# A change to a kernel

A Trainium2 kernel in raw Bass. Each change is traced through the code before it is run; then its result is given, and at the end why.

## The inputs

From the reference program:

~~~python
kernel_name = 'mk_flamingo_gated_d2_seqx_r8_8a3694'
~~~

The reference program's inputs, by name, type and shape:

~~~text
x: float32 [8, 128, 256]
ctx_2048: float32 [8, 128, 256]
mask_BxS2_bk0: bool [8, 128]
g_xattn: float32 [2]
g_ffn: float32 [2]
L0_xattn_ssm_kernel: float32 [16, 256]
L0_xattn_D: float32 [16]
L0_ffn_gate_w: float32 [64, 256]
L0_ffn_mask_up_w: float32 [8, 256, 8]
L0_ffn_gate_proj_w: float32 [8, 176, 256]
L0_ffn_up_proj_w: float32 [8, 176, 256]
L0_ffn_down_proj_w: float32 [8, 256, 176]
L0_ffn_inv_map: int32 [8, 8]
L1_ffn_w_fc: float32 [640, 256]
L1_ffn_w_proj: float32 [256, 640]
~~~

## The kernel

This version passes the check below. Parts that the changes do not touch are left out, as marked.

~~~python
import numpy as np
import concourse.bass as bass
from concourse import mybir
F32, F32R, I32, U8 = mybir.dt.float32, mybir.dt.float32r, mybir.dt.int32, mybir.dt.uint8
ALU, ACT, AXX = mybir.AluOpType, mybir.ActivationFunctionType, mybir.AxisListType.X
P = 128
B, L = 8, 256
HEADS, HD = 16, 8
Q = 4
NE, NG, GS = 64, 8, 8
NI = 176
GI = NG * NI
# ... lines 13 to 18 stand in the diff
SPAN = 11
YW = TAPS * SPAN - 3
# ... lines 21 to 49 stand in the diff
        out = [("conv", half, h), ("fold", half, h)]
        g = h // 2
        if h % 2:
# ... lines 53 to 69 left out
        step = [("toe", h)] if h < 4 else []
# ... lines 71 to 82 left out
        w_steps = w_steps[n:]
# ... lines 84 to 90 left out
    places = {}
# ... lines 92 to 94 left out
    place(HEADS_AT, [conv_head(1, k) for k in range(HEADS - len(HEADS_AT), HEADS)])
    place(ATT_AT, [[("gather", 1, HEADS // 2 - 1)], [("turn_att", 1, 0), ("turn_att", 1, 1)]])
    place(ROUTER_AT, router(1))
    place(TERNARY_AT, [[("tern_abs", "fc")], [("tern_abs", "proj")], [("tern_sum", "fc")], [("tern_sum", "proj")]] +
          [[("tern_sign", name, part)] for name in TERNARY for part in range(2)] +
          [[("turn_fc", p)] for p in range(3)] + [[("turn_proj", p)] for p in range(3)])
    place(MASK_AT, [[("mask",)]])
# ... lines 102 to 127 stand in the diff
    def use(key, bank, reads):
        uses[key] = (bank, n_use[bank], n_read[bank], reads)
# ... lines 130 to 136 stand in the diff
        if kind == "read":
            reads[kind] = len(UNITS[step[1]])
# ... lines 139 to 162 stand in the diff
NORMS = [s[1:] for s in SCHEDULE if s[0] == "stat"]
assert NORMS == [s[1:] for s in SCHEDULE if s[0] == "norm"]
def batches_of(which, k):
    return range(k * Q, (k + 1) * Q) if which in ("mix", "moe") else UNITS[k]
# ... lines 167 to 169 left out
def build(nc, x, ctx_rows, mask, g_xattn, g_ffn, kernel_rev, skip, gate_w, mask_up_w, gate_p, up_p, down_p, inv_map,
          w_fc, w_proj, out):
    at = [((nc.sbuf_base + 31) // 32) * 32]
    def region(size):
        start = at[0]
        at[0] += -(-size // 32) * 32
        assert at[0] <= nc.sbuf_usable_end, at[0] - nc.sbuf_usable_end
        return start
    def sb(name, shape, dt=F32, offset=None):
        size = int(np.prod(shape[1:])) * (1 if dt == U8 else 4)
        return nc.alloc_sbuf_tensor_at(name, shape, dt, offset=region(size) if offset is None else offset)
    x_res = sb("x_res", [P, B, L])
    ctx = sb("ctx", [P, B, L])
    ctx_ext = sb("ctx_ext", [P, 2, HEADS, 2, Q, EXT])
# ... lines 184 to 190 stand in the diff
    xt = [sb("xt0", [P, 2, 2, 512], F32R, xt_at)]
    half_m = sb("half_m", [P, 2, CW], F32R, xt_at)
# ... lines 193 to 208 stand in the diff
    xn1 = sb("xn1", [P, 2, L])
    mixer_at = at[0]
    toe = sb("toe", [P, HEADS, 256])
# ... lines 212 to 219 left out
    soft_t.append(sb("soft_t1", [P, 2, 512], F32R))
    hid_at = region(4 * JT * 4 * P)
    hid_t = sb("hid_t", [P, JT, 2, 2 * P], F32R, hid_at)
# ... lines 223 to 254 stand in the diff
    ve = sb("ve", [P, Q])
    rstd = sb("rstd", [P, Q])
    mhalf = sb("mhalf", [P, Q])
    nmax = sb("nmax", [P, Q])
# ... lines 259 to 265 stand in the diff
    valid = sb("valid", [P, 2, B])
    esum = sb("esum", [P, 2])
    rv = sb("rv", [P, 2, 2])
    banks = [nc.alloc_psum_tensor(f"bank{k}", [P, 512], F32) for k in range(8)]
    filled = [nc.alloc_semaphore(f"filled{k}") for k in range(8)]
    drained = [nc.alloc_semaphore(f"drained{k}") for k in range(8)]
    sem = nc.alloc_semaphore
    x_loaded = [sem("x_loaded0"), sem("x_loaded1")]
    ctx_loaded = [sem("ctx_loaded0"), sem("ctx_loaded1")]
    toe_loaded = [sem(f"toe_loaded{k}") for k in range(4)]
    skip_loaded = sem("skip_loaded")
    small_loaded, mask_loaded = sem("small_loaded"), sem("mask_loaded")
# ... lines 278 to 283 stand in the diff
    kv_made = sem("kv_made")
    folded, gathered = sem("folded"), sem("gathered")
    stats_done, rstd_done, normed = sem("stats_done"), sem("rstd_done"), sem("normed")
    shifted, router_exp, chosen = sem("shifted"), sem("router_exp"), sem("chosen")
    soft_shifted, soft_exp, soft_made = sem("soft_shifted"), sem("soft_exp"), sem("soft_made")
    tern_abs, tern_thr, tern_low, tern_made = sem("tern_abs"), sem("tern_thr"), sem("tern_low"), sem("tern_made")
    s_shifted, s_exp = sem("s_shifted"), sem("s_exp")
    hid_hi, hid_lo = sem("hid_hi"), sem("hid_lo")
    dve_own, pool_own = sem("dve_own"), sem("pool_own")
    stored = sem("stored")
    def psum(key):
        return banks[USES[key][0]]
    def claim(eng, key):
        bank, _, before, _ = USES[key]
        if before:
            eng.wait_ge(drained[bank], before)
    def fill(ins, key):
        ins.then_inc(filled[USES[key][0]], 1)
    def wait_filled(eng, key):
        bank, n, _, _ = USES[key]
        eng.wait_ge(filled[bank], n + 1)
    def wait_drained(eng, key, reads=None):
        bank, _, before, n = USES[key]
        eng.wait_ge(drained[bank], before + (n if reads is None else reads))
    def drain(ins, key):
        ins.then_inc(drained[USES[key][0]], 1)
# ... lines 310 to 326 left out
        if which in ("mix", "moe"):
# ... lines 328 to 331 left out
    def mixer_free(eng):
        eng.wait_ge(gathered, HEADS)
        for h in (HEADS - 2, HEADS - 1):
            wait_filled(eng, ("conv", 1, h))
        for p in range(2):
            wait_filled(eng, ("turn_att", 1, p))
    block = nc.Block()
    with block:
        @block.sync
        def _(sp):
            def rows_of(src, half):
                return src[half * Q:(half + 1) * Q].rearrange("b p l -> p b l")
            def ring_load(n):
# ... lines 345 to 348 left out
                if name[:-1] in ("gate", "up"):
# ... lines 350 to 352 left out
                    src = src[r0 * P:(r0 + n_t) * P, :].rearrange("(r p) h -> p r h", p=P)
                    dst = slot[:, 0:n_t * L].rearrange("p (r h) -> p r h", h=L)
                else:
                    kt = int(name[-1])
                    src = down_p[:, kt * P:(kt + 1) * P, :].rearrange("g h i -> h g i")
                    dst = slot[:, :].rearrange("p (g i) -> p g i", i=NI)
                sp.dma_start(dst, src).then_inc(ring_loaded[n % 3], 16)
            sp.dma_start(ctx[:, 0:Q, :], rows_of(ctx_rows, 0)).then_inc(ctx_loaded[0], 16)
            sp.dma_start(x_res[:, 0:Q, :], rows_of(x, 0)).then_inc(x_loaded[0], 16)
            sp.dma_start(skip_sb[:, :], skip.partition_broadcast(P)).then_inc(skip_loaded, 16)
            for k in range(4):
                src = bass.AP(kernel_rev.tensor, k * 4 * KPAD, [[1, P], [KPAD, 4], [1, 256]])
                sp.dma_start(toe_raw[:, 4 * k:4 * k + 4, :], src).then_inc(toe_loaded[k], 16)
# ... lines 366 to 372 stand in the diff
            for n in range(3):
                ring_load(n)
            sp.dma_start(ctx[:, Q:B, :], rows_of(ctx_rows, 1)).then_inc(ctx_loaded[1], 16)
            sp.dma_start(x_res[:, Q:B, :], rows_of(x, 1)).then_inc(x_loaded[1], 16)
            sp.dma_start(mask_words[:, :], mask.rearrange("b m -> (b m)").partition_broadcast(P)).then_inc(mask_loaded, 16)
# ... lines 378 to 384 left out
            for u, bs in enumerate(UNITS):
                wait_drained(sp, ("out", u))
                sp.dma_start(out[bs.start:bs.stop].rearrange("b p l -> p b l"),
                             x_res[:, bs.start:bs.stop, :]).then_inc(stored, 16)
            sp.wait_ge(stored, 16 * len(UNITS))
        SMALL = 16 * 6
        @block.tensor
        def _(pe):
            def split_product(dst, lhs, rhs, start, stop):
# ... lines 394 to 399 stand in the diff
                    last = pe.transpose(psum(key)[0:cols, k * rows:(k + 1) * rows], piece, ident[0:rows, 0:rows])
                fill(last, key)
            pe.wait_ge(consts_made, 2)
            for step in SCHEDULE:
# ... lines 404 to 410 stand in the diff
                    turn(step, [(ctx[:, half * Q + q, t * P:(t + 1) * P], P, P) for q in range(Q)])
                elif kind in ("turn_q", "turn_x"):
                    _, half, t = step
# ... lines 414 to 484 left out
                elif kind == "logits":
                    half = step[1]
                    wait_drained(pe, ("turn_router",))
                    for t in range(2):
                        wait_drained(pe, ("turn_x", half, t))
                    claim(pe, step)
                    for q in range(Q):
                        for kt in range(2):
                            last = split_product(psum(step)[:, q * NE:(q + 1) * NE],
                                                 lambda part: xt[half][:, kt, part, q * P:(q + 1) * P],
                                                 lambda part: router_t[:, kt, part, :], kt == 0, kt == 1)
                    fill(last, step)
# ... lines 497 to 503 stand in the diff
                    wait_drained(pe, ("turn_top", half))
                    claim(pe, step)
                    for q in range(Q):
                        last = pe.matmul(psum(step)[:, q * NE:(q + 1) * NE], top_t[half][:, q * P:(q + 1) * P], onehot[:, :],
                                         start=True, stop=True)
                    fill(last, step)
                elif kind == "turn_soft":
# ... lines 511 to 554 stand in the diff
                    claim(pe, step)
                    for k, b in enumerate(UNITS[u]):
                        half, q = divmod(b, Q)
                        for t in range(2):
                            last = pe.matmul(psum(step)[:, k * P:(k + 1) * P], qt[:, t, k * P:(k + 1) * P],
                                             ctx_ext[:, half, :, t, q, 3:3 + HD], start=t == 0, stop=t == 1)
                    fill(last, step)
                elif kind == "turn_p":
                    u = step[1]
                    pe.wait_ge(s_exp, UNITS[u].stop)
# ... lines 565 to 603 left out
        def _(act_e):
            def copy(dst, src):
                return act_e.activation(dst, src, ACT.Copy)
            for step in SCHEDULE:
# ... lines 608 to 639 left out
                elif kind == "turn_down":
# ... lines 641 to 643 left out
                    drain(copy(d_split[:, 2 * p:2 * p + n, 0, :],
                               psum(step)[:, 0:n * L].rearrange("p (r c) -> p r c", c=L)), step)
                elif kind == "mask_up":
                    _, which, c = step
# ... lines 648 to 652 left out
                    wait_filled(act_e, step)
                    for i in range(2):
                        cols = slice(i * NI, (i + 1) * NI)
# ... lines 656 to 661 stand in the diff
                    n = P * len(range(2 * p, min(2 * p + 2, JT)))
                    drain(copy(fc_t[:, :, 2 * p * P:2 * p * P + n],
                               psum(step)[:, 0:2 * n].rearrange("p (t c) -> p t c", t=2)), step)
                elif kind == "turn_proj":
# ... lines 666 to 668 left out
                    drain(copy(proj_t[:, 2 * p:2 * p + n, :],
                               psum(step)[:, 0:n * L].rearrange("p (r c) -> p r c", c=L)), step)
                elif kind == "turn_x":
                    _, half, t = step
                    if half == 0 and t == 0:
                        for w in WORDS:
                            wait_drained(act_e, ("mask_up", w, NCH - 1))
# ... lines 676 to 679 left out
                elif kind == "turn_0":
# ... lines 681 to 685 left out
                    drain(copy(qt[:, :, 0:n], psum(step)[:, 0:2 * n].rearrange("p (t n) -> p t n", t=2)), step)
                elif kind == "turn_1":
# ... lines 688 to 690 left out
                    wait_filled(act_e, step)
                    n = P * len(UNITS[u])
                    drain(copy(x1t[:, 0, :, 0:n], psum(step)[:, 0:2 * n].rearrange("p (t n) -> p t n", t=2)), step)
# ... lines 694 to 731 stand in the diff
                    for k in range(len(UNITS[u])):
                        act_e.activation(s_att[:, k, :], s_att[:, k, :], ACT.Exp, bias=nmax1[:, k:k + 1],
                                         accum_out=esum[:, k:k + 1]).then_inc(s_exp, 1)
                elif kind == "turn_p":
# ... lines 736 to 740 left out
                    drain(copy(pt[:, 0:n], psum(step)[:, 0:n]), step)
                elif kind == "hidden":
# ... lines 743 to 756 left out
                    act_e.activation(hid_t[:, j0:j0 + nj, 0, 0:rows], relu[:, n % 2, 0:nj * rows].rearrange(
                        "p (j c) -> p j c", c=rows), ACT.Square).then_inc(hid_hi, 1)
        @block.vector
        def _(dve):
            own = [0]
            def mine(ins):
                own[0] += 1
                ins.then_inc(dve_own, 1)
                dve.wait_ge(dve_own, own[0])
            def residue(dst, key, src, hi, reads=1):
                wait_drained(dve, key, reads)
                drain(dve.tensor_tensor(dst, src, hi.bitcast(F32), ALU.subtract), key)
            dve.wait_ge(consts_made, 4)
            for step in SCHEDULE:
                kind = step[0]
# ... lines 772 to 777 stand in the diff
                        last = dve.tensor_scalar(ind[:, 0, g:g + 1], pidx_f[:, 1:2], float(g), None, ALU.is_equal)
                    last.then_inc(ind_made, 1)
                    dve.wait_ge(ind_made, 1)
                    dve.tensor_scalar(ind[:, 1, :], ind[:, 0, :], pidx_f[:, 2:3], None, ALU.mult).then_inc(ind_made, 1)
# ... lines 782 to 792 stand in the diff
                    k = step[1]
                    if k == 0:
                        dve.wait_ge(skip_loaded, 16)
                    dve.wait_ge(toe_loaded[k], 16)
                    for h in range(4 * k, 4 * k + 4):
                        src = toe_raw[:, h, P:2 * P]
                        last = dve.scalar_tensor_tensor(out=toe[:, h, 0:P], in0=ident[:, :], scalar=skip_sb[:, h:h + 1],
                                                        in1=src[:, ::-1], op0=ALU.mult, op1=ALU.add)
                    last.then_inc(toe_diag, 1)
                elif kind == "stat":
                    _, which, k = step
                    rows = batches_of(which, k)
# ... lines 805 to 863 left out
                elif kind == "turn_w":
                    _, which, p = step
                    n = P * len(range(2 * p, min(2 * p + 2, TILES)))
                    cols = slice(2 * p * P, 2 * p * P + n)
# ... lines 868 to 875 left out
                elif kind == "mask_up":
                    _, which, c = step
                    k = WORDS[which] * NCH + c
                    wait_drained(dve, step, 2)
# ... lines 880 to 887 stand in the diff
                    k = TERNARY.index(step[1])
                    dve.wait_ge(tern_loaded[k], 16)
                    dve.tensor_reduce(tern[:, k, 0:1], tern_w[:, k, :], AXX, ALU.add,
                                      apply_absolute_value=True).then_inc(tern_abs, 1)
                elif kind == "tern_sum":
                    k = TERNARY.index(step[1])
                    wait_filled(dve, step)
                    drain(dve.tensor_scalar(tern[:, k, 1:2], psum(step)[:, 0:1], 1.0 / (NJ * L), 1e-5, ALU.mult, ALU.max),
# ... lines 896 to 905 left out
                elif kind == "tern_sign":
                    _, name, part = step
                    k = TERNARY.index(name)
                    w = tern_w[:, k, part * NJ:(part + 1) * NJ]
                    dve.wait_ge(tern_low, 2 * k + part + 1)
                    dve.scalar_tensor_tensor(out=w, in0=w, scalar=tern[:, k, 2:3], in1=tern_tmp[:, :], op0=ALU.is_gt,
# ... lines 912 to 921 stand in the diff
                elif kind == "turn_1":
                    n = P * len(UNITS[step[1]])
                    residue(x1t[:, 1, :, 0:n], step, psum(step)[:, 0:2 * n].rearrange("p (t n) -> p t n", t=2),
# ... lines 925 to 947 stand in the diff
                    mine(dve.tensor_tensor(v[1], v[0], rsum[:, 1, :].unsqueeze(2).broadcast_to([P, Q, NE]), ALU.mult))
                    for q in range(Q):
                        last = dve.max(top8[:, q, :], v[1][:, q, :])
                    mine(last)
# ... lines 952 to 1010 stand in the diff
                    drain(dve.scalar_tensor_tensor(out=x_res[:, b, :], in0=psum(step)[:, 0:L], scalar=tg[:, 2:3],
# ... lines 1012 to 1025 stand in the diff
                elif kind == "read":
                    u = step[1]
                    bs = UNITS[u]
                    n = len(bs)
                    dve.wait_ge(s_exp, bs.stop)
# ... lines 1031 to 1033 left out
                    for k, b in enumerate(bs):
                        drain(dve.scalar_tensor_tensor(out=x_res[:, b, :], in0=psum(step)[:, k * L:(k + 1) * L],
# ... lines 1036 to 1131 left out
~~~

## The check

Each version is built for the chip and then run in the instruction-level simulator with its race detector on. The run must end, and the outputs must be finite and agree with the reference within bounds. A version can fail by a data race, a semaphore race, a deadlock, NaN or inf, wrong values, a read of memory that it has not written, or a refusal by the build. The simulator fills memory that was never written with NaN and refuses most reads of bytes that still belong to an earlier tile. The race detector takes semaphore waits and drains, with what follows from them, as order. Queue order serves between TensorE's matmuls and transposes, except in the row-tile case below; on another engine it does not order a compute instruction's write after an earlier compute instruction's read, whatever the distance. It also counts as data races, when nothing orders them, two engines on one PSUM bank and 32-partition quadrant, reads included; two matmuls from different row tiles of one tiling mode into one bank and quadrant; and two Pool instructions in which different Q7 cores both read or both write the same 16 partitions, the cores being counted from each operand's start partition. A wait on an engine's compute instruction covers its earlier compute instructions. Most reads of SBUF or PSUM bytes last written under another tensor's name are refused, padding included.

## Change 1, to the kernel above

~~~diff
--- before.py
+++ after.py
@@ -13,6 +13,10 @@
 TILES = GI // P
 CW = 2 * NI
 NCH = GI // CW
+PAIR = 2
+BLOCKS = B // PAIR
+COLS = PAIR * P
+SLOTS = 4
 NJ = 640
 JT = NJ // P
 TAPS = 5
@@ -21,29 +25,29 @@
 EXT = 15
 KPAD = 384
 EPS = 1e-5
-DONE_TILES = [range(0, 2), range(2, 5), range(5, 8), range(8, 11)]
 WORDS = {"gate": 0, "up": 1}
 TERNARY = ["fc", "proj"]
-UNITS = [range(0, 2), range(2, 4), range(4, 6), range(6, 7), range(7, 8)]
+UNITS = [range(0, 2), range(2, 4), range(4, 6), range(6, 8)]
 RING_LOADS = ["gate0", "gate1", "gate2", "up0", "up1", "up2", "down0", "down1"]
 RING_LAST = {"gate0": ("turn_w", "gate", 1), "gate1": ("turn_w", "gate", 3), "gate2": ("turn_w", "gate", 5),
              "up0": ("turn_w", "up", 1), "up1": ("turn_w", "up", 3), "up2": ("turn_w", "up", 5),
              "down0": ("turn_down", 5), "down1": ("turn_down", 5)}
-WEIGHT_STEPS_AFTER = [0, 0, 0, 0, 1, 1, 2, 2, 1, 2, 2, 0, 1, 3, 1, 2, 1, 2, 2, 2, 2]
-HEADS_AFTER = [1, 3, 0, 1, 2, 1, 2, 2, 0]
-HEADS_AT = [1, 2, 2, 3]
-ATT_AT = [5, 6]
-ROUTER_AT = [7, 9, 11, 13, 13, 15, 16, 17, 19]
-MASK_AT = [9]
-TERNARY_AT = [11, 14, 15, 16, 19, 20, 23, 23, 24, 25, 26, 27, 29, 30]
-LAYER1_AT = [[20, 22, 24, 25, 27, 28, 31, 33, 34, 35, 36, 38],
-             [35, 37, 38, 41, 43, 44, 46, 48, 49, 50, 51, 53],
-             [49, 51, 53, 55, 56, 57, 59, 61, 63, 64, 65, 67],
-             [61, 63, 65, 66, 67, 70, 71, 72, 75, 76, 77, 79],
-             [66, 68, 70, 70, 73, 74, 76, 78, 79, 80, 82, 84]]
+WEIGHT_STEPS_AFTER = [0, 0, 0, 1, 0, 2, 0, 3, 0, 1, 2, 1, 1, 2, 1, 5, 3, 0, 0, 4, 2]
+HEADS_AFTER = [2, 2, 1, 2, 0, 1, 2, 2, 0]
+HEADS_AT = [1, 3, 3, 3]
+ATT_AT = [3, 6]
+ROUTER_AT = [7, 11, 13, 19, 19, 21, 23, 24, 37]
+MASK_AT = [2]
+TERNARY_AT = [18, 20, 21, 22, 26, 27, 29, 32, 33, 45, 51, 51, 51, 51]
+LAYER1_AT = [[35, 37, 38, 40, 44, 45, 49, 50, 53, 58, 58, 59],
+             [51, 51, 53, 54, 57, 58, 62, 62, 63, 64, 66, 68],
+             [73, 75, 79, 80, 82, 83, 86, 87, 89, 90, 94, 100],
+             [88, 88, 90, 92, 94, 94, 94, 101, 101, 104, 104, 104]]
+def pair_of(k):
+    return range(k * PAIR, (k + 1) * PAIR)
 def make_schedule():
     w_steps = [("turn_w", "gate", p) for p in range(6)] + [("turn_w", "up", p) for p in range(6)] + [("turn_router",)]
-    w_steps += [("mask_up", w, c) for w in ("gate", "up") for c in range(NCH)]
+    w_steps += [("groups",)] + [("mask_up", w, c) for w in ("gate", "up") for c in range(NCH)]
     w_steps += [("turn_down", p) for p in range(6)]
     assert sum(WEIGHT_STEPS_AFTER) == len(w_steps)
     def conv_head(half, h):
@@ -102,26 +106,26 @@
     for u, where in enumerate(LAYER1_AT):
         place(where, layer1(u))
     late = []
-    for k in range(B * NCH):
-        b, c = k // NCH, k % NCH
-        s.append(("chunk", b, c))
-        s += places.pop(2 * k, [])
-        s += late
-        s += places.pop(2 * k + 1, [])
-        late = [("turn_a", b, c)] + ([("down", b)] if c == NCH - 1 else [])
+    for n in range(BLOCKS * TILES):
+        k, r = n // TILES, n % TILES
+        s += [("spread", k, r), ("gate", k, r)]
+        s += places.pop(2 * n, [])
+        s += [("up", k, r)] + late
+        s += places.pop(2 * n + 1, [])
+        late = [("feed", k, r)] + ([("down", b) for b in pair_of(k)] if r == TILES - 1 else [])
     s += late
     for k in sorted(places):
         s += places[k]
     return s
 SCHEDULE = make_schedule()
-G0, U0, G1, U1, Y0, Y1, TR, DN = range(8)
+GA, UP, D0, D1, SP, TR, Y0, Y1 = range(8)
 def plan_psum():
-    early = [G0, U0, G1, U1, TR]
-    late = [TR, DN]
-    mixed = [Y0, Y1]
+    early = [GA, UP, D0, D1, TR]
+    late = [TR]
+    mixed = [TR, Y0, Y1]
     n_early = n_late = n_mixed = 0
     uses, n_use, n_read = {}, [0] * 8, [0] * 8
-    first_chunk = SCHEDULE.index(("chunk", 0, 0))
+    first_chunk = SCHEDULE.index(("spread", 0, 0))
     conv_end = SCHEDULE.index(("gather", 1, HEADS // 2 - 1))
     tail = SCHEDULE.index(("down", B - 1))
     conv = 0
@@ -130,7 +134,7 @@
         n_use[bank] += 1
         n_read[bank] += reads
     reads = {"turn_ctx": 3, "turn_q": 3, "turn_router": 2, "turn_w": 2, "mask_up": 4, "turn_down": 2, "tern_sum": 1,
-             "turn_fc": 1, "turn_proj": 1, "turn_att": 1, "turn_x": 2, "logits": 2, "turn_top": 1, "flat": 3,
+             "turn_fc": 1, "turn_proj": 1, "turn_att": 1, "turn_x": 2, "logits": 2, "turn_top": 1, "flat": 2,
              "turn_soft": 1, "turn_0": 1, "turn_1": 2, "scores": 1, "turn_p": 1, "read": 1, "hidden": 1, "out": 1}
     for i, step in enumerate(SCHEDULE):
         kind = step[0]
@@ -139,24 +143,25 @@
         if kind == "conv":
             use(step, [Y0, Y1][conv % 2], 2)
             conv += 1
-        elif kind == "chunk":
-            k = (step[1] * NCH + step[2]) % 2
-            use(("gate",) + step[1:], [G0, G1][k], 1)
-            use(("up",) + step[1:], [U0, U1][k], 2)
-        elif kind == "turn_a":
-            use(step, TR, 2)
-        elif kind == "down":
-            use(step, DN, 1)
+        elif kind == "spread":
+            use(step, SP, 1)
+        elif kind == "gate":
+            use(step, GA, 1)
+            use(("up",) + step[1:], UP, 3)
+        elif kind == "feed":
+            if step[2] == 0:
+                for b in pair_of(step[1]):
+                    use(("down", b), [D0, D1][b % 2], 1)
         elif kind in reads:
             n = reads[kind]
             if i < first_chunk or i > tail:
                 use(step, early[n_early % len(early)], n)
                 n_early += 1
             elif i < conv_end:
-                use(step, late[n_late % 2], n)
+                use(step, late[n_late % len(late)], n)
                 n_late += 1
             else:
-                use(step, mixed[n_mixed % 2], n)
+                use(step, mixed[n_mixed % len(mixed)], n)
                 n_mixed += 1
     return uses
 USES = plan_psum()
@@ -184,7 +189,7 @@
     w_split = sb("w_split", [P, 2, 2, 2, GI], F32R)
     toe_raw = nc.alloc_sbuf_tensor_at("toe_raw", [P, HEADS, 256], F32, offset=at[0] - 4 * 8 * GI)
     d_split = sb("d_split", [P, TILES, 2, L], F32R)
-    m_stack = sb("m_stack", [P, 2, GI], F32R)
+    m_stack = sb("m_stack", [P, 2, GI + P], F32R)
     fc_t = sb("fc_t", [P, 2, NJ], F32R)
     proj_t = sb("proj_t", [P, JT, L], F32R)
     xt_at = region(4 * 2 * 2 * 512)
@@ -193,16 +198,19 @@
     soft_at = region(4 * 2 * 512)
     soft_t = [sb("soft_t0", [P, 2, 512], F32R, soft_at)]
     mu4 = sb("mu4", [P, 2, 4, 4 * 32], F32R, soft_at)
-    ring_at = region(4 * TILES * 2 * P)
-    a_t = sb("a_t", [P, TILES, 2, P], F32R, ring_at)
-    a_at = region(4 * GI)
-    act = sb("act", [P, GI], F32, a_at)
-    silu_at = region(4 * 2 * CW)
-    silu = sb("silu", [P, 2, CW], F32, silu_at)
+    ring_at = region(4 * 3 * GI)
     ring = [sb(f"ring{k}", [P, GI], F32, ring_at + 4 * GI * k) for k in range(3)]
-    assert ring_at + 12 * GI <= silu_at + 4 * 2 * CW
-    rts = [[sb(f"rt0_{k}", [P, Q * NE], F32, a_at + 4 * Q * NE * k) for k in range(4)]]
-    top_t = [sb("top_t0", [NE, 512], F32, silu_at)]
+    a_t = sb("a_t", [P, SLOTS, 2, COLS], F32R, ring_at)
+    silu = sb("silu", [P, 2, COLS], F32, ring_at + 4 * SLOTS * 2 * COLS)
+    scaled = sb("scaled", [P, COLS], F32, ring_at + 4 * (SLOTS + 1) * 2 * COLS)
+    assert 4 * ((SLOTS + 1) * 2 + 1) * COLS == 2 * 4 * GI
+    group_e = sb("group_e", [P, GI], F32R, ring_at + 2 * 4 * GI)
+    rts = [sb("rt0", [P, 4, Q * NE], F32)]
+    top_at = region(4 * 512)
+    top_t = [sb("top_t0", [P, 512], F32R, top_at)]
+    inv_i = sb("inv_i", [P, NE], I32, top_at)
+    inv_f = sb("inv_f", [P, 2, NE], F32, top_at + 4 * NE)
+    router_w = sb("router_w", [NE, L], F32, top_at + 12 * NE)
     xn_at = region(4 * Q * L)
     xn = sb("xn", [P, Q, L], F32, xn_at)
     soft_parts = sb("soft_parts", [P, Q * 2, 4, 32], F32, xn_at)
@@ -223,32 +231,30 @@
     tern_w = sb("tern_w", [P, 2, 2 * NJ], F32, hid_at)
     x1t = sb("x1t", [P, 2, 2, 2 * P], F32R)
     qt = sb("qt", [P, 2, 2 * P])
-    neg = sb("neg", [P, B * P])
+    neg = sb("neg", [P, 2 * P])
+    top_t.append(sb("top_t1", [P, 512], F32R))
+    tern_tmp = sb("tern_tmp", [P, NJ])
     s_att = sb("s_att", [P, 2, P])
     pt = sb("pt", [P, 2 * P])
-    relu_at = region(4 * (4 * Q * NE + 512))
+    relu_at = region(4 * 3 * 512)
     relu = sb("relu", [P, 2, 512], F32, relu_at)
     hsq = sb("hsq", [P, 512], F32, relu_at + 4 * 2 * 512)
-    rts.append([sb(f"rt1_{k}", [P, Q * NE], F32, relu_at + 4 * Q * NE * k) for k in range(4)])
-    top_t.append(sb("top_t1", [NE, 512], F32, relu_at + 16 * Q * NE))
+    rts.append(sb("rt1", [P, 4, Q * NE], F32, relu_at))
     assert at[0] <= mixer_end, at[0] - mixer_end
     at[0] = mixer_end
     mask_words = sb("mask_words", [P, B * P // 4], I32)
     mask_sb = mask_words[:, :].bitcast(U8)
-    tern_tmp = sb("tern_tmp", [P, NJ])
     ident = sb("ident", [P, P])
     ones = sb("ones", [P, P])
-    router_w = sb("router_w", [NE, L])
     router_t = sb("router_t", [P, 2, 2, NE], F32R)
     mu = sb("mu", [P, 2, NE])
-    onehot = sb("onehot", [NE, NE])
-    inv_i = sb("inv_i", [NE, NE], I32)
-    inv_f = sb("inv_f", [NE, 2, NE])
+    onehot = sb("onehot", [P, NE], F32R)
+    counts = sb("counts", [P, NG])
     skip_sb = sb("skip_sb", [P, HEADS])
     gates = sb("gates", [P, 4])
     tg = sb("tg", [P, 4])
-    pidx = sb("pidx", [P, 3], I32)
-    pidx_f = sb("pidx_f", [P, 3])
+    pidx = sb("pidx", [P, 4], I32)
+    pidx_f = sb("pidx_f", [P, 4])
     ind = sb("ind", [P, 2, 4])
     stats = sb("stats", [P, Q, 6])
     mv = sb("mv", [P, Q, 2])
@@ -259,7 +265,6 @@
     nmax1 = sb("nmax1", [P, 2])
     rsum = sb("rsum", [P, 2, Q])
     top8 = sb("top8", [P, Q, 8])
-    scal = sb("scal", [P, B, NG])
     gmax = sb("gmax", [P, 3, Q * NG])
     tern = sb("tern", [P, 2, 6])
     out_scale = sb("out_scale", [P, 3])
@@ -278,6 +283,8 @@
     tern_loaded = [sem("tern_loaded0"), sem("tern_loaded1")]
     ring_loaded = [sem(f"ring_loaded{k}") for k in range(3)]
     consts_made = sem("consts_made")
+    groups_counted, groups_made = sem("groups_counted"), sem("groups_made")
+    fed = sem("fed")
     toe_diag, toe_off = sem("toe_diag"), sem("toe_off")
     tanh_done = sem("tanh_done")
     mu4_made, onehot_made, ind_made = sem("mu4_made"), sem("onehot_made"), sem("ind_made")
@@ -366,7 +373,7 @@
             sp.dma_start(router_w[:, :], gate_w).then_inc(small_loaded, 16)
             sp.dma_start(gates[:, 0:2], g_xattn.partition_broadcast(P)).then_inc(small_loaded, 16)
             sp.dma_start(gates[:, 2:4], g_ffn.partition_broadcast(P)).then_inc(small_loaded, 16)
-            sp.dma_start(inv_i[:, :], inv_map.rearrange("a b -> (a b)").partition_broadcast(NE)).then_inc(small_loaded, 16)
+            sp.dma_start(inv_i[:, :], inv_map.rearrange("a b -> (a b)").partition_broadcast(P)).then_inc(small_loaded, 16)
             for kt in range(2):
                 sp.dma_start(mu[:, kt, :].rearrange("p (g s) -> p g s", g=NG),
                              mask_up_w[:, kt * P:(kt + 1) * P, :].rearrange("g h s -> h g s")).then_inc(small_loaded, 16)
@@ -394,6 +401,9 @@
                 for i, (a, b) in enumerate(((0, 0), (1, 0), (0, 1))):
                     last = pe.matmul(dst, lhs(a), rhs(b), start=start and i == 0, stop=stop and i == 2)
                 return last
+            def block_cols(k):
+                half, i = divmod(k, Q // PAIR)
+                return half, slice(i * COLS, (i + 1) * COLS)
             def turn(key, pieces, waits=()):
                 claim(pe, key)
                 for k, (piece, rows, cols) in enumerate(pieces):
@@ -404,7 +414,7 @@
                 kind = step[0]
                 if kind == "warm":
                     for _ in range(step[1]):
-                        pe.matmul(banks[DN][:, 0:P], ones[:, :], ident[:, :], start=True, stop=True)
+                        pe.matmul(banks[SP][:, 0:P], ones[:, :], ident[:, :], start=True, stop=True)
                 elif kind == "turn_ctx":
                     _, half, t = step
                     pe.wait_ge(ctx_loaded[half], 16)
@@ -497,7 +507,8 @@
                 elif kind == "turn_top":
                     half = step[1]
                     pe.wait_ge(chosen, half + 1)
-                    turn(step, [(rts[half][3][:, q * NE:(q + 1) * NE], P, NE) for q in range(Q)])
+                    pairs = rts[half][:, 2:4, :].rearrange("p a (b c) -> p (a b) c", c=2 * NE)
+                    turn(step, [(pairs[:, q, :], P, P) for q in range(Q)])
                 elif kind == "flat":
                     half = step[1]
                     pe.wait_ge(onehot_made, 1)
@@ -511,44 +522,55 @@
                     _, half, gh = step
                     pe.wait_ge(soft_made, half + 1)
                     turn(step, [(soft_parts[:, 2 * q + gh].rearrange("p a c -> p (a c)"), P, P) for q in range(Q)])
-                elif kind == "chunk":
-                    _, b, c = step
-                    half, q = b // Q, b % Q
-                    if b == 0 and c == 0:
-                        for which in WORDS:
-                            for k in range(NCH):
-                                wait_drained(pe, ("mask_up", which, k))
-                    for gh in range(2):
-                        wait_drained(pe, ("turn_soft", half, gh))
-                    claim(pe, ("gate", b, c))
-                    claim(pe, ("up", b, c))
-                    rows = slice(q * P, (q + 1) * P)
-                    cols = slice(c * CW, (c + 1) * CW)
-                    ops = [(xt[half][:, kt, pa, rows], kt, pb) for kt in range(2) for pa, pb in ((0, 0), (0, 1), (1, 0))]
-                    for i, (lhs, kt, part) in enumerate(ops):
-                        for w, name in enumerate(("gate", "up")):
-                            pe.matmul(psum((name, b, c))[:, 0:CW], lhs, w_split[:, w, kt, part, cols],
-                                      start=i == 0, stop=False)
-                    for w, name in enumerate(("gate", "up")):
-                        fill(pe.matmul(psum((name, b, c))[:, 0:CW], soft_t[half][:, c // 2, rows], m_stack[:, w, cols],
-                                       start=False, stop=True), (name, b, c))
-                elif kind == "turn_a":
-                    _, b, c = step
-                    wait_drained(pe, ("up", b, c))
-                    turn(step, [(act[:, r * P:(r + 1) * P], P, P) for r in DONE_TILES[c]])
-                elif kind == "down":
-                    b = step[1]
-                    if b == 0:
+                elif kind == "spread":
+                    _, k, r = step
+                    half, cols = block_cols(k)
+                    if k == 0 and r == 0:
+                        pe.wait_ge(groups_made, 1)
+                    wait_drained(pe, ("turn_top", half))
+                    claim(pe, step)
+                    fill(pe.matmul(psum(step)[:, 0:COLS], group_e[:, r * P:(r + 1) * P], top_t[half][:, cols],
+                                   start=True, stop=True), step)
+                elif kind in ("gate", "up"):
+                    _, k, r = step
+                    half, cols = block_cols(k)
+                    if k == 0 and r == 0:
+                        for n in range(NCH):
+                            wait_drained(pe, ("mask_up", kind, n))
+                    if r == 0 and kind == "gate":
+                        for t in range(2):
+                            wait_drained(pe, ("turn_x", half, t))
+                            wait_drained(pe, ("turn_soft", half, t))
+                    claim(pe, step)
+                    w = WORDS[kind]
+                    dst = psum(step)[:, 0:COLS]
+                    tile = slice(r * P, (r + 1) * P)
+                    for kt in range(2):
+                        for pw, px in ((0, 0), (0, 1), (1, 0)):
+                            pe.matmul(dst, w_split[:, w, kt, pw, tile], xt[half][:, kt, px, cols],
+                                      start=kt + pw + px == 0, stop=False)
+                    halves = [(gh, r * P + gh * P) for gh in range(2) if r == TILES // 2 or (r > TILES // 2) == gh]
+                    for gh, m0 in halves:
+                        last = pe.matmul(dst, m_stack[:, w, m0:m0 + P], soft_t[half][:, gh, cols],
+                                         start=False, stop=gh == halves[-1][0])
+                    fill(last, step)
+                elif kind == "feed":
+                    _, k, r = step
+                    n = k * TILES + r
+                    if k == 0 and r == 0:
                         for p in range(6):
                             wait_drained(pe, ("turn_down", p))
-                    claim(pe, step)
-                    for r in range(TILES):
-                        for c in range(NCH):
-                            if r == DONE_TILES[c].start:
-                                wait_drained(pe, ("turn_a", b, c))
-                        last = split_product(psum(step)[:, 0:L], lambda part: a_t[:, r, part, :],
+                    wait_drained(pe, ("up", k, r))
+                    for i, b in enumerate(pair_of(k)):
+                        if r == 0:
+                            claim(pe, ("down", b))
+                        last = split_product(psum(("down", b))[:, 0:L],
+                                             lambda part: a_t[:, n % SLOTS, part, i * P:(i + 1) * P],
                                              lambda part: d_split[:, r, part, :], r == 0, r == TILES - 1)
-                    fill(last, step)
+                        if r == TILES - 1:
+                            fill(last, ("down", b))
+                    if r < TILES - 1:
+                        last.then_inc(fed, 1)
                 elif kind == "scores":
                     u = step[1]
                     wait_drained(pe, ("turn_0", u))
@@ -656,6 +678,12 @@
                         g = 2 * (c % 2) + i
                         drain(act_e.activation(half_m[:, k % 2, cols], psum(step)[:, cols], ACT.Copy,
                                                scale=ind[:, 1, g:g + 1]), step)
+                elif kind == "groups":
+                    act_e.wait_ge(groups_counted, 1)
+                    for p in (4, 5):
+                        wait_filled(act_e, ("turn_w", "up", p))
+                    copy(group_e[:, :].rearrange("p (g i) -> p g i", i=NI),
+                         counts[:, :].unsqueeze(2).broadcast_to([P, NG, NI])).then_inc(groups_made, 1)
                 elif kind == "turn_fc":
                     p = step[1]
                     wait_filled(act_e, step)
@@ -694,38 +722,39 @@
                 elif kind == "top":
                     half = step[1]
                     act_e.wait_ge(shifted, half + 1)
-                    act_e.activation(rts[half][0][:, :], rts[half][0][:, :], ACT.Exp).then_inc(router_exp, 1)
+                    act_e.activation(rts[half][:, 0, :], rts[half][:, 0, :], ACT.Exp).then_inc(router_exp, 1)
                 elif kind == "turn_top":
                     half = step[1]
-                    if half == 0:
-                        wait_filled(act_e, ("turn_down", 5))
-                    wait_filled(act_e, step)
-                    drain(copy(top_t[half][:, :], psum(step)[0:NE, :]), step)
+                    wait_filled(act_e, step)
+                    drain(copy(top_t[half][:, :], psum(step)[:, :]), step)
                 elif kind == "soft":
                     half = step[1]
                     act_e.wait_ge(soft_shifted, half + 1)
-                    act_e.activation(rts[half][1][:, :], rts[half][1][:, :], ACT.Exp).then_inc(soft_exp, 1)
+                    act_e.activation(rts[half][:, 1, :], rts[half][:, 1, :], ACT.Exp).then_inc(soft_exp, 1)
                 elif kind == "turn_soft":
                     _, half, gh = step
                     wait_filled(act_e, step)
                     drain(copy(soft_t[half][:, gh, :], psum(step)[:, :]), step)
-                elif kind == "chunk":
-                    _, b, c = step
-                    n = b * NCH + c
+                elif kind == "gate":
+                    _, k, r = step
+                    n = k * TILES + r
                     if n == 0:
-                        wait_filled(act_e, ("flat", 0))
+                        wait_filled(act_e, ("turn_down", 5))
                     if n >= 2:
-                        wait_drained(act_e, ("up", (n - 2) // NCH, (n - 2) % NCH))
-                    wait_filled(act_e, ("gate", b, c))
-                    drain(act_e.activation(silu[:, n % 2, :], psum(("gate", b, c))[:, 0:CW], ACT.Silu), ("gate", b, c))
-                elif kind == "turn_a":
-                    _, b, c = step
-                    if b >= 1:
-                        wait_filled(act_e, ("down", b - 1))
-                    wait_filled(act_e, step)
-                    r = DONE_TILES[c]
-                    drain(copy(a_t[:, r.start:r.stop, 0, :],
-                               psum(step)[:, 0:len(r) * P].rearrange("p (r n) -> p r n", n=P)), step)
+                        wait_drained(act_e, ("spread", (n - 2) // TILES, (n - 2) % TILES))
+                    wait_filled(act_e, step)
+                    drain(act_e.activation(silu[:, n % 2, :], psum(step)[:, 0:COLS], ACT.Silu), step)
+                elif kind == "up":
+                    _, k, r = step
+                    n = k * TILES + r
+                    if n >= SLOTS:
+                        k0, r0 = divmod(n - SLOTS, TILES)
+                        if r0 < TILES - 1:
+                            act_e.wait_ge(fed, k0 * (TILES - 1) + r0 + 1)
+                        else:
+                            wait_filled(act_e, ("down", pair_of(k0)[-1]))
+                    wait_drained(act_e, step, 1)
+                    drain(copy(a_t[:, n % SLOTS, 0, :], psum(step)[:, 0:COLS]), step)
                 elif kind == "scores":
                     u = step[1]
                     act_e.wait_ge(s_shifted, u + 1)
@@ -772,6 +801,7 @@
                 if kind == "consts":
                     dve.wait_ge(small_loaded, SMALL)
                     dve.tensor_scalar(pidx[:, 1:2], pidx[:, 0:1], 3, 3, ALU.logical_shift_right, ALU.bitwise_and)
+                    dve.tensor_scalar(pidx[:, 3:4], pidx[:, 0:1], 0, NE - 1, ALU.logical_shift_right, ALU.bitwise_and)
                     mine(dve.tensor_scalar(pidx[:, 2:3], pidx[:, 0:1], 5, 1, ALU.logical_shift_right, ALU.bitwise_and))
                     mine(dve.tensor_copy(pidx_f[:, :], pidx[:, :]))
                     for g in range(4):
@@ -782,11 +812,16 @@
                     mine(dve.tensor_copy(inv_f[:, 0, :], inv_i[:, :]))
                     mine(dve.tensor_scalar(inv_f[:, 1, :], inv_f[:, 0, :], 0.0, float(NE), ALU.is_lt, ALU.mult))
                     mine(dve.tensor_tensor(inv_f[:, 0, :], inv_f[:, 0, :], inv_f[:, 1, :], ALU.add))
-                    dve.tensor_scalar(onehot[:, :], inv_f[:, 0, :], pidx_f[0:NE, 0:1], None, ALU.is_equal).then_inc(onehot_made, 1)
+                    dve.tensor_scalar(onehot[:, :], inv_f[:, 0, :], pidx_f[:, 3:4], None, ALU.is_equal).then_inc(onehot_made, 1)
+                    dve.wait_ge(onehot_made, 1)
+                    dve.tensor_reduce(counts[:, :], onehot[:, :].bitcast(F32).rearrange("p (g s) -> p g s", s=GS), AXX,
+                                      ALU.add).then_inc(groups_counted, 1)
                     mu_in = mu[:, :, :].rearrange("p t (a c) -> p (t a) c", c=32).unsqueeze(2).broadcast_to([P, 4, 4, 32])
                     hi = mu4[:, 0, :, :].rearrange("p b (k c) -> p b k c", c=32)
                     lo = mu4[:, 1, :, :].rearrange("p b (k c) -> p b k c", c=32)
                     dve.tensor_copy(hi, mu_in).then_inc(mu4_made, 1)
+                    dve.tensor_scalar(m_stack[:, :, GI // 2:GI // 2 + P], ones[:, :].unsqueeze(1).broadcast_to([P, 2, P]), 0.0,
+                                      None, ALU.mult)
                     dve.wait_ge(mu4_made, 1)
                     dve.tensor_tensor(lo, mu_in, hi.bitcast(F32), ALU.subtract).then_inc(mu4_made, 1)
                 elif kind == "toe":
@@ -880,8 +915,9 @@
                     for i in range(2):
                         cols = slice(i * NI, (i + 1) * NI)
                         g = 2 * (c % 2) + i
+                        m0 = c * CW + (P if c >= NCH // 2 else 0)
                         drain(dve.scalar_tensor_tensor(
-                            out=m_stack[:, WORDS[which], c * CW + i * NI:c * CW + (i + 1) * NI], in0=psum(step)[:, cols],
+                            out=m_stack[:, WORDS[which], m0 + i * NI:m0 + (i + 1) * NI], in0=psum(step)[:, cols],
                             scalar=ind[:, 0, g:g + 1], in1=half_m[:, k % 2, cols].bitcast(F32), op0=ALU.mult,
                             op1=ALU.subtract), step)
                 elif kind == "tern_abs":
@@ -912,10 +948,8 @@
                                              op1=ALU.subtract).then_inc(tern_made, 1)
                 elif kind == "mask":
                     dve.wait_ge(mask_loaded, 16)
-                    mixer_free(dve)
                     mine(dve.tensor_reduce(valid[:, 0, :], mask_sb.rearrange("p (b m) -> p b m", b=B), AXX, ALU.max))
-                    dve.tensor_scalar(valid[:, 1, :], valid[:, 0, :], tg[:, 1:2], None, ALU.mult)
-                    mine(dve.tensor_scalar(neg[:, :], mask_sb, -1.0, 1e30, ALU.add, ALU.mult))
+                    mine(dve.tensor_scalar(valid[:, 1, :], valid[:, 0, :], tg[:, 1:2], None, ALU.mult))
                 elif kind == "turn_x":
                     _, half, t = step
                     residue(xt[half][:, t, 1, :], step, psum(step)[:, :], xt[half][:, t, 0, :])
@@ -925,23 +959,21 @@
                             x1t[:, 0, :, 0:n])
                 elif kind == "logits":
                     half = step[1]
-                    if half == 0:
-                        wait_filled(dve, ("turn_down", 5))
-                    else:
+                    if half == 1:
                         mixer_free(dve)
-                    rt = rts[half]
+                    rt = [rts[half][:, k, :] for k in range(4)]
                     wait_filled(dve, step)
                     z = psum(step)[:, 0:Q * NE].rearrange("p (q e) -> p q e", q=Q)
                     drain(dve.tensor_reduce(nmax[:, :], z, AXX, ALU.max, negate=True), step)
                     wait_drained(dve, step, 1)
-                    r0 = rt[0][:, :].rearrange("p (q e) -> p q e", q=Q)
+                    r0 = rt[0].rearrange("p (q e) -> p q e", q=Q)
                     drain(dve.tensor_tensor(r0, z, nmax[:, :].unsqueeze(2).broadcast_to([P, Q, NE]), ALU.add), step)
                     wait_drained(dve, step)
                     dve.nop().then_inc(shifted, 1)
                 elif kind == "top":
                     half = step[1]
-                    rt = rts[half]
-                    v = [r[:, :].rearrange("p (q e) -> p q e", q=Q) for r in rt]
+                    v = [rts[half][:, k, :].rearrange("p (q e) -> p q e", q=Q) for k in range(4)]
+                    parts = rts[half][:, 2:4, :].rearrange("p a (b c) -> p (a b) c", c=2 * NE)
                     dve.wait_ge(router_exp, half + 1)
                     mine(dve.tensor_reduce(rsum[:, 0, :], v[0], AXX, ALU.add))
                     mine(dve.reciprocal(rsum[:, 1, :], rsum[:, 0, :]))
@@ -952,59 +984,54 @@
                     for q in range(Q):
                         last = dve.match_replace(v[2][:, q, :], top8[:, q, :], v[1][:, q, :], 0.0)
                     mine(last)
-                    dve.tensor_tensor(rt[3][:, :], rt[1][:, :], rt[2][:, :], ALU.subtract).then_inc(chosen, 1)
+                    mine(dve.tensor_tensor(v[0], v[1], v[2], ALU.subtract))
+                    mine(dve.tensor_copy(parts[:, :, 0:NE].bitcast(F32R), v[0]))
+                    dve.tensor_tensor(parts[:, :, NE:2 * NE].bitcast(F32R), v[0], parts[:, :, 0:NE], ALU.subtract).then_inc(chosen, 1)
                 elif kind == "flat":
                     half = step[1]
-                    rt = rts[half]
+                    rt = [rts[half][:, k, :] for k in range(4)]
                     wait_filled(dve, step)
                     f = psum(step)[:, 0:Q * NE]
-                    f3 = f.rearrange("p (n s) -> p n s", s=GS)
-                    dst = scal[:, half * Q:(half + 1) * Q, :].rearrange("p q g -> p (q g)")
-                    drain(dve.tensor_reduce(dst, f3, AXX, ALU.add), step)
-                    drain(dve.tensor_scalar(rt[0][:, :], f, 0.0, -1e9, ALU.is_equal, ALU.mult), step)
-                    wait_drained(dve, step, 2)
-                    drain(dve.tensor_tensor(rt[2][:, :], f, rt[0][:, :], ALU.add), step)
+                    drain(dve.tensor_scalar(rt[0], f, 0.0, -1e9, ALU.is_equal, ALU.mult), step)
+                    wait_drained(dve, step, 1)
+                    wait_filled(dve, ("turn_top", half))
+                    drain(dve.tensor_tensor(rt[2], f, rt[0], ALU.add), step)
                     wait_drained(dve, step)
-                    v2 = rt[2][:, :].rearrange("p (n s) -> p n s", s=GS)
-                    v1 = rt[1][:, :].rearrange("p (n s) -> p n s", s=GS)
+                    v2 = rt[2].rearrange("p (n s) -> p n s", s=GS)
+                    v1 = rt[1].rearrange("p (n s) -> p n s", s=GS)
                     mine(dve.tensor_reduce(gmax[:, 0, :], v2, AXX, ALU.max))
                     dve.tensor_tensor(v1, v2, gmax[:, 0, :].unsqueeze(2).broadcast_to([P, Q * NG, GS]),
                                       ALU.subtract).then_inc(soft_shifted, 1)
                 elif kind == "soft":
                     half = step[1]
-                    rt = rts[half]
-                    v1 = rt[1][:, :].rearrange("p (n s) -> p n s", s=GS)
-                    v0 = rt[0][:, :].rearrange("p (n s) -> p n s", s=GS)
+                    rt = [rts[half][:, k, :] for k in range(4)]
+                    v1 = rt[1].rearrange("p (n s) -> p n s", s=GS)
+                    v0 = rt[0].rearrange("p (n s) -> p n s", s=GS)
                     dve.wait_ge(soft_exp, half + 1)
                     mine(dve.tensor_reduce(gmax[:, 1, :], v1, AXX, ALU.add))
                     mine(dve.reciprocal(gmax[:, 2, :], gmax[:, 1, :]))
                     mine(dve.tensor_tensor(v0, v1, gmax[:, 2, :].unsqueeze(2).broadcast_to([P, Q * NG, GS]), ALU.mult))
-                    src = rt[0][:, :].rearrange("p (n c) -> p n c", c=32).unsqueeze(2).broadcast_to([P, 2 * Q, 2, 32])
+                    src = rt[0].rearrange("p (n c) -> p n c", c=32).unsqueeze(2).broadcast_to([P, 2 * Q, 2, 32])
                     for t in range(2):
                         wait_filled(dve, ("turn_x", half, t))
                     mine(dve.tensor_copy(soft_parts[:, :, 0:2, :].bitcast(F32R), src))
                     dve.tensor_tensor(soft_parts[:, :, 2:4, :].bitcast(F32R), src, soft_parts[:, :, 0:2, :],
                                       ALU.subtract).then_inc(soft_made, 1)
-                elif kind == "chunk":
-                    _, b, c = step
-                    n = b * NCH + c
-                    if n == 0:
-                        wait_filled(dve, ("turn_top", 0))
-                    if b:
-                        wait_filled(dve, ("turn_a", b - 1, min(c + 1, NCH - 1)))
-                    wait_drained(dve, ("gate", b, c))
-                    wait_filled(dve, ("up", b, c))
-                    for i in range(2):
-                        cols = slice(i * NI, (i + 1) * NI)
-                        g = 2 * c + i
-                        drain(dve.scalar_tensor_tensor(out=act[:, g * NI:(g + 1) * NI], in0=silu[:, n % 2, cols],
-                                                       scalar=scal[:, b, g:g + 1], in1=psum(("up", b, c))[:, cols],
-                                                       op0=ALU.mult, op1=ALU.mult), ("up", b, c))
-                elif kind == "turn_a":
-                    _, b, c = step
-                    r = DONE_TILES[c]
-                    residue(a_t[:, r.start:r.stop, 1, :], step,
-                            psum(step)[:, 0:len(r) * P].rearrange("p (r n) -> p r n", n=P), a_t[:, r.start:r.stop, 0, :])
+                elif kind == "gate":
+                    _, k, r = step
+                    wait_drained(dve, step)
+                    wait_filled(dve, ("spread", k, r))
+                    ins = dve.tensor_tensor(scaled[:, :], silu[:, (k * TILES + r) % 2, :], psum(("spread", k, r))[:, 0:COLS], ALU.mult)
+                    drain(ins, ("spread", k, r))
+                elif kind == "up":
+                    _, k, r = step
+                    n = k * TILES + r
+                    up = psum(step)[:, 0:COLS]
+                    wait_drained(dve, ("spread", k, r))
+                    wait_filled(dve, step)
+                    drain(dve.tensor_tensor(up, scaled[:, :], up, ALU.mult), step)
+                    wait_drained(dve, step, 2)
+                    drain(dve.tensor_tensor(a_t[:, n % SLOTS, 1, :], up, a_t[:, n % SLOTS, 0, :].bitcast(F32), ALU.subtract), step)
                 elif kind == "down":
                     b = step[1]
                     wait_filled(dve, step)
@@ -1012,14 +1039,18 @@
                                                    in1=x_res[:, b, :], op0=ALU.mult, op1=ALU.add), step)
                 elif kind == "scores":
                     u = step[1]
+                    bs = UNITS[u]
+                    if u == 0:
+                        mixer_free(dve)
+                    mine(dve.tensor_scalar(neg[:, 0:len(bs) * P], mask_sb[:, bs.start * P:bs.stop * P], -1.0, 1e30, ALU.add,
+                                           ALU.mult))
                     if u:
                         wait_filled(dve, ("turn_p", u - 1))
                     wait_filled(dve, step)
-                    bs = UNITS[u]
                     n = len(bs)
                     s2 = s_att[:, 0:n, :].rearrange("p k m -> p (k m)")
                     drain(dve.scalar_tensor_tensor(out=s2, in0=psum(step)[:, 0:n * P], scalar=1.0 / float(np.sqrt(L)),
-                                                   in1=neg[:, bs.start * P:bs.stop * P], op0=ALU.mult, op1=ALU.add),
+                                                   in1=neg[:, 0:n * P], op0=ALU.mult, op1=ALU.add),
                           step)
                     wait_drained(dve, step)
                     dve.tensor_reduce(nmax1[:, 0:n], s_att[:, 0:n, :], AXX, ALU.max, negate=True).then_inc(s_shifted, 1)
~~~

### Trace

1. Hunks in order.
- Constants: PAIR=2, BLOCKS=4, COLS=256, SLOTS=4; UNITS has four pairs; new placement tables; `pair_of`; step `groups`.
- Schedule: `chunk`/`turn_a` give way to `spread`, `gate`, `up`, `feed` for n=0..43.
- PSUM plan: banks GA, UP, D0, D1, SP, TR, Y0, Y1; `late=[TR]`; `flat` 2 reads, `up` 3, `down` claimed at feed r=0.
- SBUF: `m_stack` widened by P; `a_t`, `silu`, `scaled`, `group_e` laid over the ring; `inv_i`, `inv_f`, `router_w` laid under `top_t0`; `neg`, `top_t1`, `tern_tmp` in the mixer area; `counts`, `pidx[:, 3]`.
- Semaphores `groups_counted`, `groups_made`, `fed`; `inv_i` loaded on P partitions.
- PE: warm bank SP, `turn_top` pieces, new steps.
- ACT: `groups`, `turn_top` loses a wait, `gate`, `up`.
- DVE: `consts` additions, `mask_up` offset m0, `mask` loses `neg` and `mixer_free`, `logits` half 0 loses a wait, `top`, `flat`, `gate`, `up`, `scores`.

2. Counts. `w_steps` is 6+6+1+1+8+6=28. The new table runs 0,0,0,1,1,3,3,6,6,7,9,10,11,13,14,19,22,22,22,26,28, so the assert holds. HEADS_AFTER sums to 12, plus four HEADS_AT entries makes 16. TERNARY_AT has 14 entries for 4+4+3+3 steps.

3. Ring overlay in bytes. `a_t` is 4·2·256·4=8192, `silu` 8192..10240, `scaled` 10240..11264. The assert reads 4·11·256=11264 against 8·1408=11264. `group_e` fills 11264..16896, which is ring2. Loads by n%3: ring2 takes gate2 and up2; down0 goes to ring0, down1 to ring1. The last readers of up2 are covered by `wait_filled(act_e, ("turn_w", "up", p))` for p 4, 5. `silu` is first written after `wait_filled(act_e, ("turn_down", 5))` at n=0. `scaled` follows through `wait_drained(dve, step)` on the gate. The `a_t` hi write waits `wait_drained(act_e, step, 1)`, the DVE multiply, which follows the same chain. The ring's last PE reader precedes all three.

4. `top_at` overlay: 256+512+1024=1792 of 2048 bytes. ACT overwrites it at `turn_top` 0 after `wait_filled`. That transpose waits `chosen`, a DVE increment later than the `inv_f` readers, and follows `turn_router` on PE, the reader of `router_w`. The removed `turn_down` waits guarded `rts[0]` and `top_t0` inside the ring; both now own regions, so nothing is left unguarded. The writer of `top_t1` and the `tern_tmp` writer: the first follows `logits` half 1 with `mixer_free(dve)` through `chosen`; the second is left out.

5. SBUF total. Growth: `m_stack` +1024, `rt0` +4096, `top_at` +2048. Shrink: `tern_tmp` −2560, `router_w` −1024, `inv_*` −768, `scal` −256; the ring stays about 16.9 KB. The net is near +2.5 KB, and the full total cannot be formed from the printed lines. In the mixer area `neg` −3072, `top_t1` +2048, `tern_tmp` +2560 give +1536 against an unprinted `mixer_end`.

6. `silu`/`scaled` reuse. `silu[n%2]` is read by the DVE instruction that drains `("spread", n)`; ACT at n=2 waits on spread 0, at n=43 on spread 41. `scaled` at n+1 overwrites what `up` n read in its first multiply. Between them stands `wait_drained(dve, step, 2)`, which needs drain 1, that multiply. The read of `scaled` is preceded by `wait_drained(dve, ("spread", k, r))`. Both directions are ordered.

7. UP bank. DVE multiplies in place (drain 1), ACT copies after 1 (drain 2), DVE subtracts after 2 (drain 3); PE claims only after all three drains of the `up` group before. The engines take turns, so no bank conflict. `tensor_tensor(up, scaled, up)` has one PSUM input and an fp32 PSUM write, both allowed by the Trainium skill, PSUM — Partial Sum Buffer. The next group starts with `kt + pw + px == 0`, true only on its first matmul.

8. `a_t` slots and `fed`. `fed` gains 10 per block. n=4: k0=0, r0=0, waits 1, feed 0. n=14: r0=10, waits on `("down", 1)` filled, the last matmul of feed 10. n=15: k0=1, r0=0, waits 11, feed 11. n=43: (3,6), waits 37. Feed n−4 is issued after up n−3, so it precedes. The lo write follows ACT's copy. Matmuls complete in program order per the Trainium skill, TensorE: Matmul & The Clock Gate, so one increment covers both batches. At r=10 `fill` replaces `fed`.

9. Bank order against plan order. `("up", k, r)` is registered at `gate` but executed later; `("down", b)` stays open over 11 feeds. UP, D0, D1 are shared with `early`, used only before the first spread or after `("down", 7)`. Step `("up",3,10)` and feed (3,10) precede that tail, and places 88+ pop afterwards. No other user falls inside an open group. With `late=[TR]`, `turn_x` (1,0) and (1,1) share TR; each is drained by ACT then DVE before the next claim, and the half-1 router steps sit at places 7 onward.

10. Deadlock question. Block k=2 starts at n=22, place 44, and needs `turn_top` 1 and `turn_soft` 1; the last ROUTER_AT entry is 37. Downs 0,1 are issued with up n=11, before place 23; layer 0 starts at 35. Downs 2,3 at place 45, layer 1 at 51; downs 4,5 at 67, layer 2 at 73; downs 6,7 before 88. Ternary steps end at 51; unit 0 has 12 entries in LAYER1_AT, the eighth at 50 and the ninth at 53. Whether `hidden` is ninth or later is decided in left-out lines; `turn_0`, `scores`, `turn_p`, `read`, two stat/norm pairs and `turn_1` make at least nine other steps around it.

11. Values. `parts` row q holds hi in 0:64 and lo in 64:128; the transpose puts them on partitions 0..63 and 64..127. `onehot` compares against p&63, so `flat` sums hi+lo. `spread` gives Σ_e counts[e,g]·top[e], the old `scal`. The hi copy overwrites `v[2]` after `mine(...)` on its reader. `flat` overwrites `rt[2]` only after `wait_filled(dve, ("turn_top", half))`.

12. `m_stack` layout. GI//2=704; zeros fill 704..832; c≥2 writes from 832 to 1536. r=0..4 uses gh 0 at r·128. r=5: gh 0 reads 640..768 (64 data, 64 zero); gh 1 reads 768..896 (64 zero, then original columns 704..768). r=10 reads 1408..1536. All columns are written.

13. The zero fill is an added DVE instruction without an increment. Its PE readers wait on `mask_up` drains, later DVE instructions, which cover it. It reads `ones` after `consts_made` 4. The added `pidx[:, 3:4]` write is covered by the next `mine`. Its first write under the name `m_stack` is to fresh bytes.

14. `neg` per unit. The write at u+1 follows `wait_drained(dve, step)` on the reader of u; u=0 waits `mixer_free`. `mask` now touches only `valid` and `mask_sb`, outside the mixer; its read of `tg[:, 1:2]` depends on a left-out wait.

15. Weighing. No printed line yields a certain fault. The open risks are the two space asserts and unprinted waits. The riskiest new access is the three-engine turn on UP with the `a_t` slot reuse, closed by `wait_drained(act_e, step, 1)`, `wait_drained(dve, step, 2)` and the `fed` wait. The forecast is that it passes.

Verdict before the run: it passes the check (chance of passing: 66 in 100).

### Result

The version passed the check. It also gave the right result on a Trainium2 chip.

## Why change 1 passed

A near version failed with a data race:

~~~text
PsumBankConflict: PSUM bank conflict (core 0): Activation READ(bank0) and the earlier PE WRITE(bank0) both use PSUM bank 0, partitions 0-31, and nothing orders them: the earlier instruction is PE instruction #344 and engine Activation is only synchronized with PE instructions through #337.
Prior Instruction I-760 :  PE Matmult out=[dt.float32@bank0_set+256:[[512, 128], [1, 256]]] in=[dt.float32r@soft_t0_60_set:[[1024, 128], [1, 256]], dt.float32r@m_stack_55_set+1536:[[3072, 128], [1, 128]]] start_tensor_calc=False stop_tensor_calc=True tile_size=(128, 128) tile_position=(0, 0)  update:S[filled0]++1
[cut]
~~~

From that version to this one (the hunks that bear on the fault; one other is left out):

~~~diff
--- before.py
+++ after.py
@@ -119,7 +119,7 @@
     return s
 SCHEDULE = make_schedule()
-GU0, GU1, D0, D1, SP, TR, Y0, Y1 = range(8)
+GA, UP, D0, D1, SP, TR, Y0, Y1 = range(8)
 def plan_psum():
-    early = [GU0, GU1, D0, D1, TR]
+    early = [GA, UP, D0, D1, TR]
     late = [TR]
     mixed = [TR, Y0, Y1]
@@ -147,7 +147,6 @@
             use(step, SP, 1)
         elif kind == "gate":
-            k = (step[1] * TILES + step[2]) % 2
-            use(step, [GU0, GU1][k], 1)
-            use(("up",) + step[1:], [GU0, GU1][k], 3)
+            use(step, GA, 1)
+            use(("up",) + step[1:], UP, 3)
         elif kind == "feed":
             if step[2] == 0:
@@ -543,9 +542,7 @@
                             wait_drained(pe, ("turn_x", half, t))
                             wait_drained(pe, ("turn_soft", half, t))
-                    if kind == "gate":
-                        claim(pe, step)
+                    claim(pe, step)
                     w = WORDS[kind]
-                    at0 = 0 if kind == "gate" else COLS
-                    dst = psum(step)[:, at0:at0 + COLS]
+                    dst = psum(step)[:, 0:COLS]
                     tile = slice(r * P, (r + 1) * P)
                     for kt in range(2):
@@ -758,5 +755,5 @@
                             wait_filled(act_e, ("down", pair_of(k0)[-1]))
                     wait_drained(act_e, step, 1)
-                    drain(copy(a_t[:, n % SLOTS, 0, :], psum(step)[:, COLS:2 * COLS]), step)
+                    drain(copy(a_t[:, n % SLOTS, 0, :], psum(step)[:, 0:COLS]), step)
                 elif kind == "scores":
                     u = step[1]
@@ -1030,5 +1027,5 @@
                     _, k, r = step
                     n = k * TILES + r
-                    up = psum(step)[:, COLS:2 * COLS]
+                    up = psum(step)[:, 0:COLS]
                     wait_drained(dve, ("spread", k, r))
                     wait_filled(dve, step)
~~~

The tightest place is the PSUM placement of the new `gate` and `up` steps. PE issues `up` after `gate` with only the steps placed at `2 * n` between them and no wait on the gate's reader, while ACT reads the gate result for `ACT.Silu`. This version keeps them apart with `use(step, GA, 1)` and `use(("up",) + step[1:], UP, 3)`, and both kinds run `claim(pe, step)`, so each group starts only after the previous readers of its own bank have drained.

The near version put both in `[GU0, GU1][k]`, gate in columns 0:256 and up in 256:512, and claimed only `if kind == "gate":`. ACT's `wait_filled(act_e, step)` covered the gate group alone. The message shows this: ACT is synchronized through PE instruction #337, the earlier write is #344, seven later, which is one `up` group (six weight matmuls plus one mask matmul). I-760 writes `bank0_set+256` from `m_stack_55_set+1536`, the `up` half (GI + P = 1536). The message is cut before naming the ACT read. The offset (r = 0), `soft_t0` and bank 0 make I-760 the last matmul of the first `up` group. ACT's copy into `a_t` waits behind that group's fill, which leaves the Silu of the first gate.

The rule is in the message and in the Trainium skill, PSUM — Partial Sum Buffer: two engines on one bank and quadrant collide even at disjoint columns. The near version on a chip: not run.

The trace in hindsight. Steps 7 to 9 decided it: UP's three drains, the `fed` counts and bank order. The trace never tested GA against UP, the separation the near version lacked; step 7 covered only turns inside UP.

False: step 5, "The net is near +2.5 KB". It missed the removed `silu_at` region of 4·2·352 = 2816 bytes; with `counts` at +32 the net is about −224 bytes. False: step 4, `top_t0` "inside the ring". The old `top_t0` sat at `silu_at`, 11264 + 5632 = 16896 bytes past `ring_at`, where the ring ends; only `rts[0]` lay inside it. Step 9's claim that `turn_x` (1,0) and (1,1) share TR under `late` has no printed support: `late` ends at the gather at place 3, and the half-1 router steps from place 7 onward draw from `mixed`. Step 10's count of nine is right, but it gives no order, so it rested on left-out lines. Step 3's ring assignment, step 4's `tern_tmp` writer, step 5's totals and step 14's `tg[:, 1:2]` wait also rested on left-out lines. The pass settles both space asserts and those waits.

To carry over. When two matmul groups are issued back to back and the first is read by ACT or DVE while the second is written, check that they map to different PSUM banks or quadrants, or that PE waits for the reader's drain; disjoint columns of one bank do not separate them.
